# A change to a kernel

A Trainium2 kernel in raw Bass. Each change is traced through the code before it is run; then its result is given, and at the end why.

## The inputs

From the reference program:

~~~python
kernel_name = 'mk_adaln_d1_jaxref_r4_8f7cc7'
_drawn_inputs = setup_inputs
def setup_inputs(seed: int=0):
    np.random.seed(seed)
    _w = jnp.asarray
    def _L0_attn_setup():
        import jax, jax.numpy as jnp
        import numpy as np
        import math
        DIM = 256
        H = 16
        DK = DIM // H
        SEG = 128
        NN = 2
        DIL = 4
        B, L = (2, 2048)
        def _attn(q, k, v):
            scores = jnp.einsum('bshqd,bshkd->bshqk', q, k) / math.sqrt(q.shape[-1])
            a = jax.nn.softmax(scores, axis=-1)
            return jnp.einsum('bshqk,bshkd->bshqd', a, v)
        key = jax.random.key(seed)
        ks = jax.random.split(key, 9)
        scale = 1.0 / math.sqrt(DIM)
        def lin(k):
            return jax.random.normal(k, (DIM, DIM), jnp.float32) * scale
        return {'x': jax.random.normal(ks[0], (B, L, DIM), jnp.float32), 'Wq': lin(ks[1]), 'bq': jnp.zeros((DIM,), jnp.float32), 'Wk': lin(ks[2]), 'bk': jnp.zeros((DIM,), jnp.float32), 'Wv': lin(ks[3]), 'bv': jnp.zeros((DIM,), jnp.float32), 'Wo': lin(ks[4]), 'bo': jnp.zeros((DIM,), jnp.float32)}
    _L0_attn_in = _L0_attn_setup()
    def _L0_ffn_setup():
        import jax, jax.numpy as jnp
        import numpy as np
        B, N, D, E, R, K = (4, 512, 256, 8, 64, 2)
        key = jax.random.key(seed)
        ks = jax.random.split(key, 5)
        scale = 0.02
        return {'x': jax.random.normal(ks[0], (B, N, D), dtype=jnp.float32), 'gate_w': jax.random.normal(ks[1], (D, E), dtype=jnp.float32) * scale, 'Wu': jax.random.normal(ks[2], (E, D, R), dtype=jnp.float32) * scale, 'Wv': jax.random.normal(ks[3], (E, D, R), dtype=jnp.float32) * scale, 'Wo': jax.random.normal(ks[4], (E, R, D), dtype=jnp.float32) * scale}
    _L0_ffn_in = _L0_ffn_setup()
    _L0_c = _w((lambda *s: np.random.randn(*s).astype(np.float32) * 0.05)(8, 256))
    _L0_wmod = _w((lambda *s: np.random.randn(*s).astype(np.float32) * 0.05)(256, 6 * 256) * 256 ** (-0.5))
    _d = {'L0_attn_x': _L0_attn_in['x'], 'L0_attn_Wq': _L0_attn_in['Wq'], 'L0_attn_bq': _L0_attn_in['bq'], 'L0_attn_Wk': _L0_attn_in['Wk'], 'L0_attn_bk': _L0_attn_in['bk'], 'L0_attn_Wv': _L0_attn_in['Wv'], 'L0_attn_bv': _L0_attn_in['bv'], 'L0_attn_Wo': _L0_attn_in['Wo'], 'L0_attn_bo': _L0_attn_in['bo'], 'L0_ffn_gate_w': _L0_ffn_in['gate_w'], 'L0_ffn_Wu': _L0_ffn_in['Wu'], 'L0_ffn_Wv': _L0_ffn_in['Wv'], 'L0_ffn_Wo': _L0_ffn_in['Wo'], 'L0_c': _L0_c, 'L0_wmod': _L0_wmod}
    _x0 = _d['L0_attn_x']
    _d['L0_attn_x'] = jax.random.normal(jax.random.fold_in(jax.random.key(seed), 1), (8, 2048, 256), dtype=_x0.dtype)
    del _x0
    return _d
def setup_inputs(seed=0):
    import zlib
    import numpy as np
    out = dict(_drawn_inputs(seed))
    spreads = {'L0_attn_bq': (0.0, 0.8),
     'L0_attn_bk': (0.0, 0.8),
     'L0_attn_bv': (0.0, 0.1),
     'L0_attn_bo': (0.0, 0.332)}
    factors = {'L0_ffn_gate_w': 8.0, 'L0_ffn_Wu': 8.0, 'L0_ffn_Wv': 8.0, 'L0_ffn_Wo': 8.0}
    for name, (base, spread) in spreads.items():
        noise = np.random.default_rng([zlib.crc32(name.encode()), seed]).standard_normal(out[name].shape)
        drawn = base * np.exp(spread * noise) if base else spread * noise
        out[name] = jnp.asarray(drawn.astype(out[name].dtype))
    for name, factor in factors.items():
        out[name] = (out[name] * factor).astype(out[name].dtype)
    return out
~~~

## The kernel

This version passes the check below. Parts that the changes do not touch are left out, as marked.

~~~python
from contextlib import ExitStack
import concourse.bass as bass
from concourse import mybir
ALU = mybir.AluOpType
ACT = mybir.ActivationFunctionType
AX_X = mybir.AxisListType.X
F32 = mybir.dt.float32
F32R = mybir.dt.float32r
BF16 = mybir.dt.bfloat16
U32 = mybir.dt.uint32
P = 128
DIM = 256
CH = DIM // P
HEADS = 16
DK = DIM // HEADS
HP = HEADS // CH
DIL = 4
ND = P // DIL
NG = 5
NEXP, RANK = 8, 64
ER = NEXP * RANK
EPS = 1e-5
SLOTS = 12
STACK = 6 * DK
ROWS = STACK + 2 * SLOTS
Q_PARTS = [0, 0, 1, 0, 2, 1]
K_PARTS = [0, 1, 0, 2, 0, 1]
VW = DK + 1
RING = 4
PROBS = 4
CONST_LOADS = 32
SILU_READY = 1
GATES_READY = 15
SETUP_V = 42
ONEHOT_READY = 7
SETUP_P = 10
def view(ap, dims):
    return bass.AP(ap.tensor, ap.offset, [ap.ap[0]] + [list(d) for d in dims])
def wait(eng, sem, value):
    if not (isinstance(value, int) and value <= 0):
        eng.wait_ge(sem, value)
def wait_apart(eng, sem, value, passed):
    if not (isinstance(value, int) and value <= 0):
        eng.wait_ge(sem, value)
        eng.sem_inc(passed, 1)
def adaln_block(nc, x, wq, bq, wk, bk, wv, bv, wo, bo, gate_w, w_up, w_gate, w_down, c, wmod, out):
# ... lines 47 to 55 left out
    with ctx:
        def sb(name, shape, dt=F32):
            return ctx.enter_context(nc.sbuf_tensor(name, shape, dt))
        def sem(name):
            return ctx.enter_context(nc.semaphore(name))
        part_scr = nc.dram_tensor("part_scr", [RING, 2, P, 3, CH * 2 * P], BF16, kind="Internal").ap()
        vseg_words = ND * HEADS * VW
        v_scr = nc.dram_tensor("v_scr", [batches * (segs + 4), ND, HEADS * VW], F32, kind="Internal").ap()
        m_scr = nc.dram_tensor("m_scr", [RING, 2, NG, HEADS, 2, P], BF16, kind="Internal").ap()
        g_scr = nc.dram_tensor("g_scr", [batches, 3 * DIM], F32, kind="Internal").ap()
# ... lines 66 to 79 left out
        QS = sb("QS", [P, RING, HP, CH, 2 * P], BF16)
        KS = sb("KS", [P, RING, HP, CH, 2 * P], BF16)
        KD = sb("KD", [P, HP * CH, SLOTS, ND], BF16)
# ... lines 83 to 111 left out
        oT_hi = sb("oT_hi", [P, CH, 2 * P], F32R)
# ... lines 113 to 127 left out
        th = sb("th", [P, ER])
        s_act = sb("s_act", [P, 2, ER])
        y32 = sb("y32", [P, 2, DIM])
        sT_hi = sb("sT_hi", [P, 2, 4, P], F32R)
        sT_lo = sb("sT_lo", [P, 2, 4, P], F32R)
        gtmp = view(x_res[0:batches, 0, 0, 0:1], [(2 * DIM, 2), (1, 2 * DIM)])
        stage = view(KS[:, 0, 0, 0, 0:2 * P].bitcast(F32), [(1, 8192)])
        ps_m = [ctx.enter_context(nc.psum_tensor(f"ps_m{n}", [P, 512], F32)) for n in range(2)]
        ps_s = [ctx.enter_context(nc.psum_tensor(f"ps_s{n}", [P, 512], F32)) for n in range(2)]
        ps_o = [ctx.enter_context(nc.psum_tensor(f"ps_o{n}", [P, 512], F32)) for n in range(2)]
        ps_d = [ctx.enter_context(nc.psum_tensor(f"ps_d{n}", [P, 512], F32)) for n in range(2)]
        lgts = ps_d[0][:, 0:2 * NEXP]
        maxT = [ps_d[i][0:NG * HEADS, 0:P] for i in range(2)]
        const_in = sem("const_in")
        gates_out = sem("gates_out")
        pads_out = sem("pads_out")
        w_ready = sem("w_ready")
        setup_v = sem("setup_v")
        setup_p = sem("setup_p")
        setup_a = sem("setup_a")
        setup_t = sem("setup_t")
        x_loaded = sem("x_loaded")
        res_loaded = sem("res_loaded")
        part_out = [sem("qpart_out"), sem("kpart_out")]
        stack_in = [sem("q_stacked"), sem("k_stacked")]
# ... lines 153 to 160 left out
        oT_done = sem("oT_done")
        attn_done = sem("attn_done")
# ... lines 163 to 175 left out
        qk_evac = sem("qk_evac")
        qk_split = sem("qk_split")
        v_evac = sem("v_evac")
# ... lines 179 to 181 left out
        mT_evac = sem("mT_evac")
# ... lines 183 to 186 left out
        oT_evac = sem("oT_evac")
        oT_split = sem("oT_split")
# ... lines 189 to 201 left out
        s2_done = sem("s2_done")
        s3_done = sem("s3_done")
        sT_evac = sem("sT_evac")
        sT_split = sem("sT_split")
# ... lines 206 to 217 left out
        def on(pair):
            return not isinstance(pair, int) or 0 <= pair < pairs
        def done(pair):
            return min(max(pair + 1, 0), pairs) if isinstance(pair, int) else pair + 1
        def rows_of(t, pair):
            if isinstance(pair, int):
                return t[pair]
            return t[bass.ds(pair, 1)].rearrange("a p i d -> (a p) i d")
        def run_steps(eng, step):
            for p in range(-4, RING):
                step(p, p % RING)
            with eng.Fori(1, pairs // RING - 1) as it:
                for u in range(RING):
                    step(RING * it + u, u)
            for p in range(pairs - RING, pairs + 2):
                step(p, p % RING)
        def seq_of(pair):
            return pair >> seq_shift
        def v_slot(pair):
            return (pair + 2 * seq_of(pair)) * 2 + 2
        @block.sync
        def _(sp):
            loads = 0
            def const_load(dst, src):
                sp.dma_start(dst, src).then_inc(const_in, 16)
                return 1
            def staged(at, n):
                return stage[:, at:at + n]
# ... lines 246 to 282 left out
            def maxima(pair, u, i):
                wait_apart(sp, mT_evac, 2 * pair + i + 1, settled)
                sp.dma_start(m_scr[u, i].rearrange("g h a q -> (g h) a q"), mT[0:NG * HEADS, :, :]).then_inc(m_out, 16)
                wait_apart(sp, m_out, 16 * (2 * pair + i + 1), settled)
                wait_apart(sp, m_in[i], 32 * pair, settled)
                for a in range(2):
                    row = STACK + a * SLOTS + 2 * u + i
                    sp.dma_start(QS[row:row + NG, u, :, :, i * P:(i + 1) * P].rearrange("g j k q -> g (j k) q"),
                                 m_scr[u, i, :, :, a, :]).then_inc(m_in[i], 16)
            def stacks(pair, u, n):
                wait_apart(sp, part_out[n], 16 * (pair + 1), settled)
                wait_apart(sp, ss_done, 16 * (pair - RING + 1), settled)
                wait_apart(sp, stack_in[n], 96 * pair, settled)
                dst = (QS, KS)[n]
                for blk, part in enumerate((Q_PARTS, K_PARTS)[n]):
                    row = 3 * CH * 2 * P
                    src = bass.AP(part_scr.tensor, part_scr[u, n, 0, part, 0:1].offset,
                                  [[row, DK], [DK * row, HP], [1, CH * 2 * P]])
                    sp.dma_start(dst[blk * DK:(blk + 1) * DK, u, :, :, :].rearrange("c j k t -> c j (k t)"),
                                 src).then_inc(stack_in[n], 16)
            def step(p, u):
# ... lines 304 to 314 left out
                if on(p):
                    wait_apart(sp, v_out, 16 * done(p + 1), settled)
                    wait_apart(sp, vblk_done, 2 * p, settled)
                    sp.dma_start(v_dil[:, 1, :], neighbours(v_slot(p) + 1)).then_inc(vdil_in[1], 16)
                if on(p + 1):
                    wait_apart(sp, v_out, 16 * done(p + 2), settled)
                    wait_apart(sp, vblk_done, 2 * p + 1, settled)
                    sp.dma_start(v_dil[:, 0, :], neighbours(v_slot(p + 1))).then_inc(vdil_in[0], 16)
# ... lines 323 to 336 left out
                if on(p + 3):
                    wait_apart(sp, v_out, 16 * (p + 3), settled)
                    wait_apart(sp, v_evac, p + 4, settled)
                    at = v_slot(p + 3)
                    sp.dma_start(
                        bass.AP(v_scr.tensor, at * vseg_words, [[HEADS * VW, ND], [vseg_words, 2], [1, HEADS * VW]]),
                        v_own[0:P:DIL, a, :, :, :].rearrange("p i h w -> p i (h w)")).then_inc(v_out, 16)
            def neighbours(slot):
                return bass.AP(v_scr.tensor, (slot - 2) * vseg_words,
                               [[3 * vseg_words, 2], [HEADS * VW, 2 * ND], [1, HEADS * VW]])
# ... lines 347 to 353 left out
        def _(pe):
            def split_mm(dst, stat, mov, first, last):
                (s_hi, s_lo), (m_hi, m_lo) = stat, mov
                nc.tensor.matmul(dst, s_hi, m_hi, start=first, stop=False)
                nc.tensor.matmul(dst, s_hi, m_lo, start=False, stop=False)
                return nc.tensor.matmul(dst, s_lo, m_hi, start=False, stop=last)
            def w(at, n):
                return w_hi[:, at:at + n], w_lo[:, at:at + n]
# ... lines 362 to 371 left out
            for n, m in enumerate((2, 5)):
                for kk in range(CH):
                    mm = nc.tensor.matmul(ps_d[1][0:batches, n * DIM:(n + 1) * DIM], sT_c[:, kk, :],
                                          mods[:, kk, m * DIM:(m + 1) * DIM], start=(kk == 0), stop=(kk == CH - 1))
            mm.then_inc(setup_t, 1)
            pe.wait_ge(setup_v, SETUP_V)
            pe.wait_ge(setup_p, SETUP_P)
            def bank_left(p, last, *before):
                wait(pe, *last)
                if isinstance(p, int):
                    for use in before:
                        wait(pe, *use)
            def x_transposed(p, u):
                pe.wait_ge(ln1_done, p + 1)
                bank_left(p, (s2_done, 2 * done(p - 5)), (qk_evac, 2 * done(p - 1)))
                for k in range(CH):
                    for i in range(2):
                        mm = nc.tensor.transpose(ps_d[0][:, (2 * k + i) * P:(2 * k + i + 1) * P],
                                                 x_in[:, u % 2, i, k * P:(k + 1) * P], ident[:, :])
                mm.then_inc(xT_done, 1)
            def down(p, i):
                pe.wait_ge(sT_split, 2 * p + 2)
                if i == 0:
                    bank_left(p, (oT_split, done(p + 1)))
                for e in range(4):
                    mm = split_mm(ps_d[1][:, i * DIM:(i + 1) * DIM], (sT_hi[:, i, e, :], sT_lo[:, i, e, :]),
                                  w(4096 + e * DIM, DIM), e == 0, e == 3)
                if i == 1:
                    mm.then_inc(down_done, 1)
            def maxima_transposed(p, i):
                pe.wait_ge(mp_done, 2 * p + i + 1)
                dst = maxT[i]
                if i == 1:
                    bank_left(p, (sT_split, 2 * done(p - 2)), (v_evac, done(p + 2)), (oT_split, done(p - 2)))
                else:
                    bank_left(p, (attn_evac, done(p - 2)), (qk_evac, 2 * done(p + 2)))
                for a in range(2):
                    mm = nc.tensor.transpose(dst[:, a * 64:(a + 1) * 64].bitcast(BF16),
                                             mparts[:, a, :, :].rearrange("p g h -> p (g h)"), identb[:, :])
                mm.then_inc(mT_done, 1)
            def experts_transposed(p, i):
                pe.wait_ge(s3_done, 2 * p + i + 1)
                if i == 0:
                    pe.wait_ge(s1_done, 2 * p + 2)
                else:
                    pe.wait_ge(sT_split, 2 * p + 1)
                for e in range(4):
                    mm = nc.tensor.transpose(ps_d[1][:, e * P:(e + 1) * P], s_act[:, i, e * P:(e + 1) * P],
                                             ident[:, :])
                mm.then_inc(sT_done, 1)
            def project(p, n):
                pe.wait_ge(h_split, p + 1)
                if n == 1:
                    pe.wait_ge(qk_evac, 2 * p + 1)
                for k in range(CH):
                    for kk in range(CH):
                        mm = split_mm(ps_d[0][:, k * 2 * P:(k + 1) * 2 * P],
                                      w(512 * n + kk * DIM + k * P, P),
                                      (h_hi[:, kk, :], h_lo[:, kk, :]), kk == 0, kk == CH - 1)
                mm.then_inc(qkv_done, 1)
            def project_v(p):
                bank_left(p, (mT_evac, 2 * done(p - 3)), (sT_split, 2 * done(p - 5)), (v_evac, p))
                for i in range(2):
                    for kk in range(CH):
                        mm = split_mm(ps_d[1][:, i * DIM:(i + 1) * DIM],
                                      (h_hi[:, kk, i * P:(i + 1) * P], h_lo[:, kk, i * P:(i + 1) * P]),
                                      w(1024 + kk * DIM, DIM), kk == 0, kk == CH - 1)
                mm.then_inc(qkv_done, 1)
            def o_transposed(p):
                pe.wait_ge(osum_done, 2 * p + 2)
                bank_left(p, (v_evac, done(p + 4)), (mT_evac, 2 * done(p + 1)), (sT_split, 2 * done(p - 1)))
                for k in range(CH):
                    for i in range(2):
                        mm = nc.tensor.transpose(
                            ps_d[1][:, (2 * k + i) * P:(2 * k + i + 1) * P],
                            o_sum[:, i, k * HP:(k + 1) * HP, :].rearrange("p h c -> p (h c)"), ident[:, :])
                mm.then_inc(oT_done, 1)
            def project_out(p):
                pe.wait_ge(oT_split, p + 1)
                bank_left(p, (qk_evac, 2 * done(p + 4)), (mT_evac, 2 * done(p + 1)), (s2_done, 2 * done(p - 1)))
                for i in range(2):
                    for kk in range(CH):
                        mm = split_mm(ps_d[0][:, i * DIM:(i + 1) * DIM],
                                      (oT_hi[:, kk, i * P:(i + 1) * P], oT_lo[:, kk, i * P:(i + 1) * P]),
                                      w(1536 + kk * DIM, DIM), kk == 0, kk == CH - 1)
                mm.then_inc(attn_done, 1)
            def g_transposed(p):
                pe.wait_ge(ln2_done, p + 1)
                pe.wait_ge(mT_evac, min(2 * p + 5, 2 * pairs) if isinstance(p, int) else 2 * p + 5)
                for k in range(CH):
                    for i in range(2):
                        mm = nc.tensor.transpose(ps_d[0][:, (2 * k + i) * P:(2 * k + i + 1) * P],
                                                 xn2[:, i, k * P:(k + 1) * P], ident[:, :])
                mm.then_inc(gT_done, 1)
            def gate_logits(p):
                pe.wait_ge(g_evac, p + 1)
                for i in range(2):
                    for kk in range(CH):
                        mm = nc.tensor.matmul(lgts[:, i * NEXP:(i + 1) * NEXP], g32[:, kk, i * P:(i + 1) * P],
                                              gatew[:, kk, :], start=(kk == 0), stop=(kk == CH - 1))
                mm.then_inc(lg_done, 1)
            def experts_up(p, i, n):
                pe.wait_ge(g_split, p + 1)
                if i == 1:
                    pe.wait_ge((s1_done, s2_done)[n], 2 * p + 1)
                elif n == 0:
                    bank_left(p, (y_done, done(p - 1)), (oT_split, p + 1))
                else:
                    pe.wait_ge(lg_read, p + 1)
                for kk in range(CH):
                    mm = split_mm(ps_d[1 - n][:, :],
                                  (g_hi[:, kk, i * P:(i + 1) * P], g_lo[:, kk, i * P:(i + 1) * P]),
                                  w(2048 + 1024 * n + 512 * kk, ER), kk == 0, kk == CH - 1)
                mm.then_inc(uv_done, 1)
            def near_keys(rows, j, k, r):
                return view(KD[0:rows, 2 * j + k, r, 0:1], [(3 * ND, 2), (1, 2 * ND)])
            def scores_for_max(p, u, t):
                i, j = divmod(t, HP)
                if t == 0:
                    pe.wait_ge(stack_in[0], 96 * (p + 1))
                    pe.wait_ge(stack_in[1], 96 * (p + 1))
                    pe.wait_ge(kd_done, min(2 * p + 3, 2 * pairs) if isinstance(p, int) else 2 * p + 3)
                if t == HP:
                    pe.wait_ge(kd_done, 2 * done(p + 1))
                wait(pe, max_done, 16 * p + t - 1)
                bank = ps_m[t % 2]
                own = slice(i * P, (i + 1) * P)
                for k in range(CH):
# ... lines 500 to 502 left out
                    mm = nc.tensor.matmul(bank[:, (2 * k + 1) * P:(2 * k + 2) * P], q,
                                          near_keys(STACK, j, k, 2 * u + i), start=True, stop=True)
                mm.then_inc(sm_done, 1)
            def scores_for_exp(p, u, t):
                i, j = divmod(t, HP)
                if j == 0:
                    pe.wait_ge(m_in[i], 32 * (p + 1))
                wait(pe, exp_done, 16 * p + t - 1)
                bank = ps_s[t % 2]
                own = slice(i * P, (i + 1) * P)
                for k in range(CH):
# ... lines 514 to 516 left out
                    for half in range(2):
                        slot = 2 * u + i + 3 * half
                        mm = nc.tensor.matmul(
                            bank[half * 2 * ND:(half + 1) * 2 * ND, (2 * k + 1) * P:(2 * k + 2) * P],
                            KD[0:ROWS, 2 * j + k, slot:slot + 2, :].rearrange("p s n -> p (s n)"), q,
                            start=True, stop=True)
                mm.then_inc(ss_done, 1)
            def probs_times_v(p, u, t):
                i, j = divmod(t, HP)
                pe.wait_ge(exp_done, 16 * p + t + 1)
                if t == 0:
                    pe.wait_ge(v_evac, p + 1)
                if j == 0:
                    pe.wait_ge(vblk_done, 2 * p + i + 1)
                if t % 2 == 0:
                    wait(pe, norm_done, 8 * p + t // 2 - 1)
                bank = ps_o[t // 2 % 2]
                for k in range(CH):
                    at = (2 * (t % 2) + k) * NG * VW
                    pr = probs[:, t % PROBS, k, :, :]
                    nc.tensor.matmul(bank[:, at:at + 4 * VW], pr[:, 1, :],
                                     v_blk[:, i, k * HP + j, :, :].rearrange("p g w -> p (g w)"),
                                     start=True, stop=True)
                    mm = nc.tensor.matmul(bank[:, at + 4 * VW:at + NG * VW], pr[:, 0, :],
                                          v_own[:, u, i, k * HP + j, :], start=True, stop=True)
                mm.then_inc(av_done, 1)
            def step(p, u):
                for t in range(16):
                    if t == 1 and on(p + 3):
                        x_transposed(p + 3, (u + 3) % RING)
                    if t == 3 and on(p + 3):
                        project(p + 3, 0)
                    if t == 7 and on(p - 1):
                        project_out(p - 1)
                    if t == 9 and on(p + 1):
                        maxima_transposed(p + 1, 0)
                    if t == 10 and on(p - 1):
                        g_transposed(p - 1)
                    if t in (0, 2) and on(p - 2):
                        experts_transposed(p - 2, t // 2)
                    if t == 3 and on(p):
                        maxima_transposed(p, 1)
                    if t == 5 and on(p + 3):
                        project(p + 3, 1)
                    if t == 8 and on(p - 2):
                        down(p - 2, 1)
                    if t == 4 and on(p + 3):
                        project_v(p + 3)
                    if t >= 12 and on(p - 1):
                        experts_up(p - 1, (t - 12) // 2, t % 2)
                    if on(p):
                        scores_for_exp(p, u, t)
                    if on(p + 1):
                        scores_for_max(p + 1, (u + 1) % RING, t)
                    if t >= 2 and on(p):
                        probs_times_v(p, u, t - 2)
                    if t < 2 and on(p - 1):
                        probs_times_v(p - 1, (u + 3) % RING, t + 14)
                    if t == 5 and on(p - 1):
                        o_transposed(p - 1)
                    if t == 7 and on(p - 2):
                        down(p - 2, 0)
                    if t == 11 and on(p - 1):
                        gate_logits(p - 1)
            run_steps(pe, step)
        @block.scalar
        def _(act):
            act.wait_ge(const_in, 16 * CONST_LOADS)
            nc.scalar.activation(sT_c[:, :, :], cT[:, :, :], ACT.Tanh, scale=0.5).then_inc(setup_a, 1)
            act.wait_ge(setup_v, SILU_READY)
            nc.scalar.activation(sT_c[:, :, :], sT_c[:, :, :], ACT.Copy, scale=0.5).then_inc(setup_a, 1)
            act.wait_ge(setup_v, SETUP_V)
            def mod(n, k, pair):
                return modT[:, bass.ds((n * CH + k) * batches + seq_of(pair), 1)]
            def modulated(p, bank, n, full, high):
                for dst in (full, high):
                    for k in range(CH):
                        ins = nc.scalar.activation(dst[:, k, :], ps_d[bank][:, k * 2 * P:(k + 1) * 2 * P],
                                                   ACT.Identity, scale=mod(n, k, p), bias=mod(n + 1, k, p))
                return ins
            def near_copy(p, u, i):
                if i == 0:
                    act.wait_ge(stack_in[1], 96 * (p + 1))
                wait(act, ss_done, 16 * (p - 3) + 8 * i + 8)
                for slot in range((2 * u + i + 2) % 8, SLOTS, 8):
                    src = view(KS[0:STACK, u, 0, 0, i * P:i * P + 1], [(2 * P, HEADS), (DIL, ND)])
                    ins = nc.scalar.activation(KD[0:STACK, :, slot, :], src, ACT.Copy)
                ins.then_inc(kd_done, 1)
            def v_blocks(p, i):
                act.wait_ge(vdil_in[i], 16 * (p + 1))
                wait(act, av_done, 16 * (p - 1) + 8 * i + 8)
                for g in range(4):
                    rows = slice(g * ND, (g + 1) * ND)
                    ins = nc.scalar.activation(
                        v_blk[rows, i, :, g, 0:DK],
                        v_dil[rows, i, :].rearrange("p (h w) -> p h w", h=HEADS)[:, :, 0:DK], ACT.Copy)
                ins.then_inc(vblk_done, 1)
            def exps(p, t):
                act.wait_ge(ss_done, 16 * p + t + 1)
                wait(act, av_done, 16 * p + t - PROBS + 1)
                nc.scalar.activation(probs[:, t % PROBS, :, :, :].rearrange("p k n q -> p (k n q)"),
                                     ps_s[t % 2][:, :], ACT.Exp).then_inc(exp_done, 1)
            def max_evac(p, i):
                act.wait_ge(mT_done, 2 * p + i + 1)
                wait(act, m_out, 16 * (2 * p + i))
                nc.scalar.activation(mT[0:NG * HEADS, :, :].rearrange("p a q -> p (a q)"),
                                     maxT[i].bitcast(BF16), ACT.Copy).then_inc(mT_evac, 1)
            def qk_copy(p, n):
                act.wait_ge(qkv_done, 3 * p + 2 * n + 1)
                wait(act, qk_split, 2 * (p - 1) + n + 1)
                wait(act, part_out[n], 16 * p)
                scale = (0.25, 1.0)[n]
                for k in range(CH):
                    src = ps_d[0][:, k * 2 * P:(k + 1) * 2 * P]
                    nc.scalar.activation(qk32[:, n, k, :], src, ACT.Identity, scale=scale, bias=bqk[:, n, k:k + 1])
                    ins = nc.scalar.activation(parts[:, n, 0, k * 2 * P:(k + 1) * 2 * P], src, ACT.Identity,
                                               scale=scale, bias=bqk[:, n, k:k + 1])
                ins.then_inc(qk_evac, 1)
            def s_copy(p, i):
                act.wait_ge(sT_done, 2 * p + i + 1)
                wait(act, down_done, p)
                nc.scalar.activation(sT_hi[:, i, :, :].rearrange("p e t -> p (e t)"), ps_d[1][:, :],
                                     ACT.Copy).then_inc(sT_evac, 1)
            def tanh_u(p, i):
                act.wait_ge(uv_done, 4 * p + 2 * i + 1)
                wait(act, s1_done, 2 * p + i)
                nc.scalar.activation(th[:, :], ps_d[1][:, :], ACT.Tanh, scale=0.5).then_inc(th_done, 1)
            def step(p, u):
                for t in range(16):
                    if t in (0, 2) and on(p - 2):
                        s_copy(p - 2, t // 2)
                    if t == 1 and on(p + 3):
                        act.wait_ge(xT_done, p + 4)
                        wait(act, qkv_done, 3 * (p + 3))
                        modulated(p + 3, 0, 0, h32, h_hi).then_inc(h_evac, 1)
                    if t == 3 and on(p + 3):
                        qk_copy(p + 3, 0)
                    if t == 3 and on(p):
                        max_evac(p, 1)
                    if t == 5 and on(p + 3):
                        qk_copy(p + 3, 1)
                    if t == 9 and on(p + 1):
                        max_evac(p + 1, 0)
                    if t == 10 and on(p - 1):
                        act.wait_ge(gT_done, p)
                        wait(act, uv_done, 4 * (p - 1))
                        modulated(p - 1, 0, 2, g32, g_hi).then_inc(g_evac, 1)
                    if t in (12, 14) and on(p - 1):
                        tanh_u(p - 1, (t - 12) // 2)
                    if t == 13 and on(p - 1):
                        act.wait_ge(dlt_done, p)
                        nc.scalar.activation(ed[:, :], dlt[:, :], ACT.Exp).then_inc(ed_done, 1)
                    if on(p):
                        exps(p, t)
                    if t == 5 and on(p - 1):
                        act.wait_ge(oT_done, p)
                        wait(act, attn_done, p - 1)
                        nc.scalar.activation(oT_hi[:, :, :].rearrange("p k t -> p (k t)"), ps_d[1][:, :],
                                             ACT.Copy).then_inc(oT_evac, 1)
                    if t == 7 and on(p + 2):
                        near_copy(p + 2, (u + 2) % RING, 1)
                    if t == 6 and on(p):
                        v_blocks(p, 1)
                    if t == 11 and on(p + 1):
                        v_blocks(p + 1, 0)
                    if t == 14 and on(p + 3):
                        near_copy(p + 3, (u + 3) % RING, 0)
            run_steps(act, step)
        @block.vector
        def _(dve):
            setup = [0]
            def setup_inc(ins):
                ins.then_inc(setup_v, 1)
                setup[0] += 1
                dve.wait_ge(setup_v, setup[0])
# ... lines 692 to 733 left out
            assert setup[0] == SETUP_V, setup[0]
            def layer_norm_stats(src, st, mv, ve, free_sem, free_val, own, at, done):
                for i in range(2):
                    nc.vector.bn_stats(st[:, i, :], src(i)).then_inc(own, 1)
                wait_apart(dve, own, at + 2, settled)
                for i in range(2):
                    nc.vector.bn_aggr(mv[:, i, :], st[:, i, :]).then_inc(own, 1)
                dve.wait_ge(own, at + 4)
                wait(dve, free_sem, free_val)
                nc.vector.tensor_scalar(ve[:, :], mv[:, :, 1], EPS, None, ALU.add).then_inc(done, 1)
            def norm1_stats(p, u):
                dve.wait_ge(x_loaded, 16 * (p + 1))
                layer_norm_stats(lambda i: x_in[:, u % 2, i, :], st1, mv1, ve1, rs1_done, p, own_ln1, 4 * p, ln1_var)
            def norm1(p, u):
                dve.wait_ge(rs1_done, p + 1)
                for i in range(2):
                    ins = nc.vector.tensor_scalar(x_in[:, u % 2, i, :], x_in[:, u % 2, i, :], mv1[:, i, 0:1],
                                                  rs1[:, i:i + 1], ALU.subtract, ALU.mult)
                ins.then_inc(ln1_done, 1)
            def max_parts(p, i):
                dve.wait_ge(max_done, 16 * p + 8 * i + 8)
                wait(dve, mT_done, 2 * p + i)
                m = view(mx[:, i, 0, 0, 0:1], [(8, HEADS), (1, 8)])
                nc.vector.tensor_reduce(negm[:, 2, :], m[:, :, 0:4], AX_X, ALU.max, negate=True)
# ... lines 758 to 768 left out
            def maxima(p, t):
                i, j = divmod(t, HP)
                dve.wait_ge(sm_done, 16 * p + t + 1)
                if j == 0:
                    wait(dve, mp_done, 2 * p + i - 1)
                nc.vector.tensor_reduce(mx[:, i, j, :, :].rearrange("p k s -> p (k s)"),
                                        ps_m[t % 2][:, :].rearrange("p (s n) -> p s n", n=ND),
                                        AX_X, ALU.max).then_inc(max_done, 1)
            def normalise(p, n):
                dve.wait_ge(av_done, 16 * p + 2 * n + 2)
                i, jj = divmod(n, 4)
                if jj == 0:
                    wait(dve, osum_done, 2 * p + i)
                bank = ps_o[n % 2]
                r = rsum[:, n % 2, :]
                nc.vector.reciprocal(r, view(bank[:, DK:DK + 1], [(VW, 4 * NG)])).then_inc(own_nm, 1)
                dve.wait_ge(own_nm, 8 * p + n + 1)
                nc.vector.tensor_tensor(o_grp[:, 4 * jj:4 * jj + 4, :, :].rearrange("p h g c -> p (h g) c"),
                                        view(bank[:, 0:1], [(VW, 4 * NG), (1, DK)]),
                                        view(r, [(1, 4 * NG), (0, DK)]), ALU.mult).then_inc(norm_done, 1)
            def v_copy(p, u):
                dve.wait_ge(qkv_done, 3 * p + 2)
                wait(dve, av_done, 16 * (p - 3))
                nc.vector.tensor_tensor(v_own[:, u, :, :, 0:DK],
                                        ps_d[1][:, :].rearrange("p (i h c) -> p i h c", i=2, h=HEADS),
                                        view(bv_bc[:, 0:1], [(0, 2), (DK, HEADS), (1, DK)]),
                                        ALU.add).then_inc(v_evac, 1)
            def attn_out(p, u):
                dve.wait_ge(attn_done, p + 1)
                wait(dve, gT_done, p)
                dve.wait_ge(xb_done, p + 1)
                g = gates[:, u % 2, 0:DIM]
                nc.vector.tensor_tensor(xn2[:, :, :], ps_d[0][:, :].rearrange("p (i d) -> p i d", i=2),
                                        view(g, [(0, 2), (1, DIM)]), ALU.mult).then_inc(attn_evac, 1)
                dve.wait_ge(attn_evac, p + 1)
                nc.vector.tensor_tensor(x_res[:, u % 2, :, :], x_res[:, u % 2, :, :], xn2[:, :, :],
                                        ALU.add).then_inc(x1_done, 1)
            def norm2_stats(p, u):
                dve.wait_ge(x1_done, p + 1)
                layer_norm_stats(lambda i: x_res[:, u % 2, i, :], st2, mv2, ve2, rs2_done, p, own_ln2, 4 * p, ln2_var)
            def norm2(p, u):
                dve.wait_ge(rs2_done, p + 1)
                for i in range(2):
                    ins = nc.vector.tensor_scalar(xn2[:, i, :], x_res[:, u % 2, i, :], mv2[:, i, 0:1],
                                                  rs2[:, i:i + 1], ALU.subtract, ALU.mult)
                ins.then_inc(ln2_done, 1)
            def top_two(p):
                dve.wait_ge(lg_done, p + 1)
                nc.vector.tensor_copy(logits[:, :, :].rearrange("p i e -> p (i e)"),
                                      lgts).then_inc(lg_read, 1)
                wait_apart(dve, lg_read, p + 1, settled)
                for i in range(2):
                    nc.vector.max(top[:, i, :], logits[:, i, :]).then_inc(own_tt, 1)
                dve.wait_ge(own_tt, 9 * p + 2)
                nc.vector.tensor_tensor(dlt[:, :], top[:, :, 1], top[:, :, 0], ALU.subtract).then_inc(dlt_done, 1)
                for i in range(2):
                    nc.vector.max_index(topi[:, i, :], top[:, i, :], logits[:, i, :]).then_inc(own_tt, 1)
                dve.wait_ge(own_tt, 9 * p + 4)
                nc.vector.tensor_copy(topf[:, :, :], topi[:, :, 0:2]).then_inc(own_tt, 1)
            def expert_weights(p):
                dve.wait_ge(ed_done, p + 1)
                nc.vector.tensor_scalar(den[:, :], ed[:, :], 2.0, 2.0, ALU.mult, ALU.add).then_inc(own_tt, 1)
                dve.wait_ge(own_tt, 9 * p + 6)
                nc.vector.reciprocal(wsel[:, 0, :], den[:, :]).then_inc(own_tt, 1)
                dve.wait_ge(own_tt, 9 * p + 7)
                nc.vector.tensor_tensor(wsel[:, 1, :], wsel[:, 0, :], ed[:, :], ALU.mult).then_inc(own_tt, 1)
                dve.wait_ge(own_tt, 9 * p + 8)
                for i in range(2):
                    for n in range(2):
                        ins = nc.vector.tensor_scalar(wone[:, n, i, :], iota8[:, :], topf[:, i, n:n + 1],
                                                      wsel[:, n, i:i + 1], ALU.is_equal, ALU.mult)
                ins.then_inc(own_tt, 1)
                dve.wait_ge(own_tt, 9 * p + 9)
                wait(dve, s3_done, 2 * p)
                nc.vector.tensor_tensor(wexp[:, :, :], wone[:, 0, :, :], wone[:, 1, :, :], ALU.add).then_inc(w_done, 1)
            def gated_u(p, i):
                dve.wait_ge(th_done, 2 * p + i + 1)
                wait(dve, sT_done, 2 * (p - 1) + i + 1)
                nc.vector.scalar_tensor_tensor(out=s_act[:, i, :], in0=th[:, :], scalar=1.0, in1=ps_d[1][:, :],
                                               op0=ALU.add, op1=ALU.mult).then_inc(s1_done, 1)
            def gated_v(p, i):
                dve.wait_ge(s1_done, 2 * p + i + 1)
                dve.wait_ge(uv_done, 4 * p + 2 * i + 2)
                nc.vector.tensor_tensor(s_act[:, i, :], s_act[:, i, :], ps_d[0][:, :], ALU.mult).then_inc(s2_done, 1)
            def experts_out(p, u):
                dve.wait_ge(down_done, p + 1)
                wait(dve, res_done, p)
                nc.vector.tensor_tensor(y32[:, :, :], ps_d[1][:, :].rearrange("p (i d) -> p i d", i=2),
                                        view(gates[:, u % 2, DIM:DIM + 1], [(0, 2), (1, DIM)]),
                                        ALU.mult).then_inc(y_done, 1)
            def low_part(dst, full, high, done):
                nc.vector.tensor_tensor(dst, full, high.bitcast(F32), ALU.subtract).then_inc(done, 1)
            def flat(t):
                return t.rearrange("p k t -> p (k t)")
            def s_low(p, i):
                dve.wait_ge(sT_evac, 2 * p + i + 1)
                low_part(flat(sT_lo[:, i, :, :]), ps_d[1][:, :], flat(sT_hi[:, i, :, :]), sT_split)
            def step(p, u):
                for t in range(16):
                    if t == 0 and on(p - 2):
                        gated_v(p - 2, 1)
                    if t == 0 and on(p):
                        max_parts(p, 1)
                    if t in (0, 2) and on(p - 2):
                        s_low(p - 2, t // 2)
                    if t == 1 and on(p - 1):
                        normalise(p - 1, 7)
                    if t == 3 and on(p + 4):
                        norm1_stats(p + 4, u)
                    if t == 6 and on(p - 1):
                        dve.wait_ge(oT_evac, p)
                        low_part(flat(oT_lo[:, :, :]), ps_d[1][:, :], flat(oT_hi[:, :, :]), oT_split)
                    if t == 6 and on(p + 4):
                        norm1(p + 4, u)
                    if t == 7 and on(p - 1):
                        attn_out(p - 1, u + 1)
                    if t == 8 and on(p + 1):
                        max_parts(p + 1, 0)
                    if t == 8 and on(p - 1):
                        norm2_stats(p - 1, u + 1)
                    if t == 9 and on(p - 1):
                        norm2(p - 1, u + 1)
                    if t == 10 and on(p - 2):
                        experts_out(p - 2, u)
                    if t == 11 and on(p - 1):
                        dve.wait_ge(g_evac, p)
                        low_part(flat(g_lo[:, :, :]), flat(g32[:, :, :]), flat(g_hi[:, :, :]), g_split)
                    if t == 5 and on(p + 3):
                        v_copy(p + 3, (u + 3) % RING)
                    if t == 12 and on(p - 1):
                        top_two(p - 1)
                    if t in (13, 15) and on(p - 1):
                        gated_u(p - 1, (t - 13) // 2)
                    if t == 14 and on(p - 1):
                        gated_v(p - 1, 0)
                        expert_weights(p - 1)
                    if t in (4, 12) and on(p):
                        normalise(p, (t - 4) // 2)
                    if on(p + 1):
                        maxima(p + 1, t)
                    if t >= 5 and t % 2 and t != 11 and on(p):
                        normalise(p, (t - 3) // 2)
            run_steps(dve, step)
        @block.gpsimd
        def _(pool):
            nc.gpsimd.memset(v_blk[:, :, :, :, :], 0.0).then_inc(setup_p, 1)
            nc.gpsimd.memset(onehot[:, :], 0.0).then_inc(setup_p, 1)
            nc.gpsimd.memset(ident[:, :], 0.0).then_inc(setup_p, 1)
            nc.gpsimd.memset(identb[:, :], 0.0).then_inc(setup_p, 1)
            nc.gpsimd.memset(neg_half[:, :], -0.5).then_inc(setup_p, 1)
            pool.wait_ge(setup_p, 5)
# ... lines 920 to 933 left out
            def qk_parts(p, n):
                pool.wait_ge(qk_evac, 2 * p + n + 1)
                x32 = qk32[:, n, :, :].rearrange("p k t -> p (k t)")
                high, mid, low = (parts[:, n, s, :] for s in range(3))
                at = 2 * (2 * p + n)
                nc.gpsimd.tensor_tensor(x32, x32, high, ALU.subtract).then_inc(own_qk, 1)
                wait_apart(pool, own_qk, at + 1, settled)
                nc.gpsimd.tensor_scalar(mid, x32, 1.0, 0.0, ALU.mult, ALU.add).then_inc(own_qk, 1)
                pool.wait_ge(own_qk, at + 2)
                nc.gpsimd.tensor_tensor(low, x32, mid, ALU.subtract).then_inc(qk_split, 1)
            def sum_groups(p, i):
                pool.wait_ge(norm_done, 8 * p + 4 * i + 4)
                wait(pool, oT_done, p)
                at = 2 * (2 * p + i)
                o = o_grp
# ... lines 949 to 956 left out
            def flat(t):
                return t[:, :, :].rearrange("p k t -> p (k t)")
            def expert_weight(p, i):
                pool.wait_ge(s2_done, 2 * p + i + 1)
                pool.wait_ge(w_done, p + 1)
                nc.gpsimd.tensor_tensor(s_act[:, i, :].rearrange("p (e r) -> p e r", e=NEXP),
                                        s_act[:, i, :].rearrange("p (e r) -> p e r", e=NEXP),
                                        view(wexp[:, i, 0:1], [(1, NEXP), (0, RANK)]),
                                        ALU.mult).then_inc(s3_done, 1)
            def last_sum(p, u):
                pool.wait_ge(y_done, p + 1)
                nc.gpsimd.tensor_tensor(x_res[:, u % 2, :, :], x_res[:, u % 2, :, :], y32[:, :, :],
                                        ALU.add).then_inc(res_done, 1)
            def inv_std(ve, rs, var, p, done):
                pool.wait_ge(var, p + 1)
                nc.gpsimd.tensor_tensor(rs[:, :], ve[:, :], neg_half[:, :], ALU.pow).then_inc(done, 1)
            def step(p, u):
                for t in range(16):
                    if t == 0 and on(p - 2):
                        expert_weight(p - 2, 1)
                    if t == 1 and on(p + 3):
                        pool.wait_ge(h_evac, p + 4)
                        wait(pool, qkv_done, 3 * (p + 3))
                        nc.gpsimd.tensor_tensor(flat(h_lo), flat(h32), flat(h_hi).bitcast(F32),
                                                ALU.subtract).then_inc(h_split, 1)
# ... lines 982 to 1002 left out
_INS = ["L0_attn_x", "L0_attn_Wq", "L0_attn_bq", "L0_attn_Wk", "L0_attn_bk", "L0_attn_Wv", "L0_attn_bv",
        "L0_attn_Wo", "L0_attn_bo", "L0_ffn_gate_w", "L0_ffn_Wu", "L0_ffn_Wv", "L0_ffn_Wo", "L0_c", "L0_wmod"]
_OUTS = [((8, 2048, 256), "float32")]
def kernel(**inputs):
# ... lines 1007 to 1012 left out
    for name in _INS:
        a = _np.ascontiguousarray(inputs[name])
        arrays[f"in_{name}_dram"] = a
        args.append(nc.dram_tensor(f"in_{name}_dram", a.shape, _mybir.dt.from_np(a.dtype), kind="ExternalInput").ap())
    for i, (shape, dtype) in enumerate(_OUTS):
        dt = _mybir.dt.from_np(_np.dtype(dtype))
        args.append(nc.dram_tensor(f"out_{i}_dram", shape, dt, kind="ExternalOutput").ap())
# ... lines 1020 to 1024 left out
~~~

## The check

Each version is built for the chip and then run in the instruction-level simulator with its race detector on. The run must end, and the outputs must be finite and agree with the reference within bounds. A version can fail by a data race, a semaphore race, a deadlock, NaN or inf, wrong values, a read of memory that it has not written, or a refusal by the build. The simulator fills memory that was never written with NaN and refuses most reads of bytes that still belong to an earlier tile. The race detector takes semaphore waits and drains, with what follows from them, as order. Queue order serves between TensorE's matmuls and transposes, except in the row-tile case below; on another engine it does not order a compute instruction's write after an earlier compute instruction's read, whatever the distance. It also counts as data races, when nothing orders them, two engines on one PSUM bank and 32-partition quadrant, reads included; two matmuls from different row tiles of one tiling mode into one bank and quadrant; and two Pool instructions in which different Q7 cores both read or both write the same 16 partitions, the cores being counted from each operand's start partition. A wait on an engine's compute instruction covers its earlier compute instructions. Most reads of SBUF or PSUM bytes last written under another tensor's name are refused, padding included.

## Change 1, to the kernel above

~~~diff
--- before.py
+++ after.py
@@ -137,7 +137,7 @@
         ps_o = [ctx.enter_context(nc.psum_tensor(f"ps_o{n}", [P, 512], F32)) for n in range(2)]
         ps_d = [ctx.enter_context(nc.psum_tensor(f"ps_d{n}", [P, 512], F32)) for n in range(2)]
         lgts = ps_d[0][:, 0:2 * NEXP]
-        maxT = [ps_d[i][0:NG * HEADS, 0:P] for i in range(2)]
+        maxT = ps_d[0][0:NG * HEADS, 0:P]
         const_in = sem("const_in")
         gates_out = sem("gates_out")
         pads_out = sem("pads_out")
@@ -400,13 +400,13 @@
                     mm.then_inc(down_done, 1)
             def maxima_transposed(p, i):
                 pe.wait_ge(mp_done, 2 * p + i + 1)
-                dst = maxT[i]
                 if i == 1:
-                    bank_left(p, (sT_split, 2 * done(p - 2)), (v_evac, done(p + 2)), (oT_split, done(p - 2)))
+                    bank_left(p, (qk_evac, 2 * done(p + 3) - (1 if on(p + 3) else 0)),
+                              (s2_done, 2 * done(p - 2)))
                 else:
                     bank_left(p, (attn_evac, done(p - 2)), (qk_evac, 2 * done(p + 2)))
                 for a in range(2):
-                    mm = nc.tensor.transpose(dst[:, a * 64:(a + 1) * 64].bitcast(BF16),
+                    mm = nc.tensor.transpose(maxT[:, a * 64:(a + 1) * 64].bitcast(BF16),
                                              mparts[:, a, :, :].rearrange("p g h -> p (g h)"), identb[:, :])
                 mm.then_inc(mT_done, 1)
             def experts_transposed(p, i):
@@ -422,7 +422,7 @@
             def project(p, n):
                 pe.wait_ge(h_split, p + 1)
                 if n == 1:
-                    pe.wait_ge(qk_evac, 2 * p + 1)
+                    bank_left(p, (mT_evac, 2 * done(p - 3)), (qk_evac, 2 * p + 1))
                 for k in range(CH):
                     for kk in range(CH):
                         mm = split_mm(ps_d[0][:, k * 2 * P:(k + 1) * 2 * P],
@@ -430,7 +430,7 @@
                                       (h_hi[:, kk, :], h_lo[:, kk, :]), kk == 0, kk == CH - 1)
                 mm.then_inc(qkv_done, 1)
             def project_v(p):
-                bank_left(p, (mT_evac, 2 * done(p - 3)), (sT_split, 2 * done(p - 5)), (v_evac, p))
+                bank_left(p, (sT_split, 2 * done(p - 5)), (oT_split, done(p - 4)), (v_evac, p))
                 for i in range(2):
                     for kk in range(CH):
                         mm = split_mm(ps_d[1][:, i * DIM:(i + 1) * DIM],
@@ -439,7 +439,7 @@
                 mm.then_inc(qkv_done, 1)
             def o_transposed(p):
                 pe.wait_ge(osum_done, 2 * p + 2)
-                bank_left(p, (v_evac, done(p + 4)), (mT_evac, 2 * done(p + 1)), (sT_split, 2 * done(p - 1)))
+                bank_left(p, (v_evac, done(p + 4)), (sT_split, 2 * done(p - 1)))
                 for k in range(CH):
                     for i in range(2):
                         mm = nc.tensor.transpose(
@@ -544,8 +544,6 @@
                 for t in range(16):
                     if t == 1 and on(p + 3):
                         x_transposed(p + 3, (u + 3) % RING)
-                    if t == 3 and on(p + 3):
-                        project(p + 3, 0)
                     if t == 7 and on(p - 1):
                         project_out(p - 1)
                     if t == 9 and on(p + 1):
@@ -554,8 +552,8 @@
                         g_transposed(p - 1)
                     if t in (0, 2) and on(p - 2):
                         experts_transposed(p - 2, t // 2)
-                    if t == 3 and on(p):
-                        maxima_transposed(p, 1)
+                    if t == 5 and on(p - 1):
+                        o_transposed(p - 1)
                     if t == 5 and on(p + 3):
                         project(p + 3, 1)
                     if t == 8 and on(p - 2):
@@ -572,8 +570,10 @@
                         probs_times_v(p, u, t - 2)
                     if t < 2 and on(p - 1):
                         probs_times_v(p - 1, (u + 3) % RING, t + 14)
-                    if t == 5 and on(p - 1):
-                        o_transposed(p - 1)
+                    if t == 3 and on(p + 3):
+                        project(p + 3, 0)
+                    if t == 4 and on(p):
+                        maxima_transposed(p, 1)
                     if t == 7 and on(p - 2):
                         down(p - 2, 0)
                     if t == 11 and on(p - 1):
@@ -620,7 +620,7 @@
                 act.wait_ge(mT_done, 2 * p + i + 1)
                 wait(act, m_out, 16 * (2 * p + i))
                 nc.scalar.activation(mT[0:NG * HEADS, :, :].rearrange("p a q -> p (a q)"),
-                                     maxT[i].bitcast(BF16), ACT.Copy).then_inc(mT_evac, 1)
+                                     maxT.bitcast(BF16), ACT.Copy).then_inc(mT_evac, 1)
             def qk_copy(p, n):
                 act.wait_ge(qkv_done, 3 * p + 2 * n + 1)
                 wait(act, qk_split, 2 * (p - 1) + n + 1)
@@ -649,10 +649,11 @@
                         act.wait_ge(xT_done, p + 4)
                         wait(act, qkv_done, 3 * (p + 3))
                         modulated(p + 3, 0, 0, h32, h_hi).then_inc(h_evac, 1)
-                    if t == 3 and on(p + 3):
-                        qk_copy(p + 3, 0)
-                    if t == 3 and on(p):
-                        max_evac(p, 1)
+                    if t == 5 and on(p - 1):
+                        act.wait_ge(oT_done, p)
+                        wait(act, attn_done, p - 1)
+                        nc.scalar.activation(oT_hi[:, :, :].rearrange("p k t -> p (k t)"), ps_d[1][:, :],
+                                             ACT.Copy).then_inc(oT_evac, 1)
                     if t == 5 and on(p + 3):
                         qk_copy(p + 3, 1)
                     if t == 9 and on(p + 1):
@@ -668,11 +669,10 @@
                         nc.scalar.activation(ed[:, :], dlt[:, :], ACT.Exp).then_inc(ed_done, 1)
                     if on(p):
                         exps(p, t)
-                    if t == 5 and on(p - 1):
-                        act.wait_ge(oT_done, p)
-                        wait(act, attn_done, p - 1)
-                        nc.scalar.activation(oT_hi[:, :, :].rearrange("p k t -> p (k t)"), ps_d[1][:, :],
-                                             ACT.Copy).then_inc(oT_evac, 1)
+                    if t == 3 and on(p + 3):
+                        qk_copy(p + 3, 0)
+                    if t == 4 and on(p):
+                        max_evac(p, 1)
                     if t == 7 and on(p + 2):
                         near_copy(p + 2, (u + 2) % RING, 1)
                     if t == 6 and on(p):
@@ -875,7 +875,7 @@
                         normalise(p - 1, 7)
                     if t == 3 and on(p + 4):
                         norm1_stats(p + 4, u)
-                    if t == 6 and on(p - 1):
+                    if t == 5 and on(p - 1):
                         dve.wait_ge(oT_evac, p)
                         low_part(flat(oT_lo[:, :, :]), ps_d[1][:, :], flat(oT_hi[:, :, :]), oT_split)
                     if t == 6 and on(p + 4):
@@ -893,8 +893,6 @@
                     if t == 11 and on(p - 1):
                         dve.wait_ge(g_evac, p)
                         low_part(flat(g_lo[:, :, :]), flat(g32[:, :, :]), flat(g_hi[:, :, :]), g_split)
-                    if t == 5 and on(p + 3):
-                        v_copy(p + 3, (u + 3) % RING)
                     if t == 12 and on(p - 1):
                         top_two(p - 1)
                     if t in (13, 15) and on(p - 1):
@@ -904,6 +902,8 @@
                         expert_weights(p - 1)
                     if t in (4, 12) and on(p):
                         normalise(p, (t - 4) // 2)
+                    if t == 4 and on(p + 3):
+                        v_copy(p + 3, (u + 3) % RING)
                     if on(p + 1):
                         maxima(p + 1, t)
                     if t >= 5 and t % 2 and t != 11 and on(p):
~~~

### Trace

1. Hunks in order.
- `maxT` becomes one view, `ps_d[0][0:80, 0:128]`; half 1 moves from bank `ps_d[1]` to `ps_d[0]`.
- `maxima_transposed(p,1)` waits on `qk_evac` (loop) and `s2_done` (peeled steps), and writes `maxT`.
- `project(p,1)` waits on `mT_evac`; `qk_evac` only in peeled steps.
- `project_v` waits on `sT_split` first; `mT_evac` is dropped, `oT_split` added.
- `o_transposed` drops `mT_evac`.
- PE step: `project(p+3,0)` to late t=3, `maxima_transposed(p,1)` to late t=4, `o_transposed` to early t=5.
- `max_evac` reads `maxT`.
- ACT step: `oT_hi` copy to early t=5, `qk_copy(p+3,0)` after `exps` at t=3, `max_evac(p,1)` after `exps` at t=4.
- DVE step: `oT_lo` split from t=6 to t=5, `v_copy` from t=5 to t=4.

2. Numbers. 8×2048 rows at 256 per pair give pairs=64 (the defining line is left out). In the loop `bank_left` waits only on its first argument; peeled steps are p=-4..3 and 60..65. PE order on `qkv_done` stays Q (t3), V (t4), K (t5): counts 3q+1, 3q+2, 3q+3.

3. Bank `ps_d[0]`, PE writers per step: xT (t1), Q (t3), max1 (t4), K (t5), out (t7), max0 (t9), gT (t10), logits (t11), up (t13, t15).
- Can Q overwrite xT before ACT reads it? `pe.wait_ge(h_split, p + 1)` follows Pool's `h_evac` wait. Ordered.
- Can max1(p) overwrite Q(p+3)? At p=10 the wait is `qk_evac` ≥ 2·14−1 = 27. `qk_copy(13,0)` raises it to 2·13+1 = 27. It matches. At p=60: 2·64−1 = 127 = `qk_copy(63,0)`. At p=61: 128, all copies done, and `s2_done` ≥ 2·60 = 120 is `gated_v(59,1)`, DVE t=0 of step 61, the last reader of the bank. DVE's earlier reads are covered by it. ACT's g modulation is covered through `gate_logits`' `g_evac` wait.
- Can K(p+3) overwrite max1(p)? With q=13: `mT_evac` ≥ 2·done(10) = 22, reached by `max_evac(10,1)` (2·10+2). ACT issues `qk_copy(13,0)` before it, so this wait also covers the Q read. For q≤2 `done` is 0 and the peeled `qk_evac` ≥ 2q+1 applies. At q=3: `mT_evac` ≥ 2.
- `project_out(p−1)`: `qk_evac` ≥ 2·done(p+3) covers `qk_copy(p+3,1)`. In the tail, step 61: `mT_evac` ≥ 2·done(61) = 124 = `max_evac(61,1)`. Closed by the peeled argument.
- max0(p+1) at t9: in the loop `attn_evac`; PE has already seen `qk_evac`. At step −1, `qk_evac` ≥ 6. At step 0 there is no `project_out`: `qk_evac` ≥ 2·done(3) = 8 is `qk_copy(3,1)`, which ACT issues after `max_evac(0,1)`.
- Step 0 start: `x_transposed(3)` after max0(0) of step −1. It waits `s2_done` 0 and `qk_evac` ≥ 6, with `qk_copy(2,1)` at ACT t5, before `max_evac(0,0)` at t9. Is that read ordered? PE's `scores_for_exp(0,·,0)` at t=0 waits `m_in[0]` ≥ 32, which follows SP's `mT_evac` ≥ 1 wait. Ordered.

4. Bank `ps_d[1]`, writers: up (t12, t14), sT (t0, t2), V (t4), oT (t5), down (t7, t8).
- V(q=p+3): `sT_split` ≥ 2·done(p−2) = 2p−2 = `s_low(p−2,1)`, DVE t=2, which follows ACT's `s_copy` through `sT_evac`. Formerly max1 carried this wait.
- Step 0: V(3) waits `v_evac` ≥ 3 = `v_copy(2)`. Step 1: `v_evac` ≥ 4, `oT_split` ≥ done(0) = 1.

5. That last value needs testing. In step 1, `project_v(4)` at t=4 waits `oT_split` ≥ done(4−4) = done(0) = min(max(1,0),64) = 1. Who raises `oT_split`? Only DVE: `if t == 5 and on(p - 1)`: `dve.wait_ge(oT_evac, p)` then `low_part(..., oT_split)`. The first increment is pair 0, in step 1 at t=5.
- It needs `oT_evac` ≥ 1: ACT step 1, t=5, after `act.wait_ge(oT_done, p)` with p=1.
- `oT_done` ≥ 1 comes from `o_transposed(0)`: PE step 1, `if t == 5 and on(p - 1)`.
- In PE's stream, t=4 precedes t=5, so the wait in `project_v(4)` stands before `o_transposed(0)`. That function also waits `v_evac` ≥ done(4) = 5, which is `v_copy(4)`, needing `qkv_done` ≥ 14 from `project_v(4)` itself.
- Is the argument live? Step 1 lies in `range(-4, RING)`, so `p+3` = 4 is a Python int and `bank_left` runs `for use in before: wait(pe, *use)`. `wait` skips only values ≤ 0; 1 is emitted as `wait_ge(oT_split, 1)`.
- Comparison with the removed wait: `maxima_transposed(p,1)` had `(oT_split, done(p - 2))` in step p. With q = p+3 the same pair is q−5; the new line uses q−4 = p−1, the pair whose transpose comes one slot later in the same step.
- The cycle: PE waits `oT_split` ≥ 1, DVE waits `oT_evac` ≥ 1, ACT waits `oT_done` ≥ 1, and `oT_done` is raised by a PE instruction behind the blocked wait. No schedule meets it.

6. Earlier steps: is anything met before step 1, t=4? For q=0..3, done(q−4) = 0, so the wait is skipped.
- Step −3: Q(0) t3, V(0) t4 (no waits; `h_split` ≥ 1 seen by Q), K(0) t5 after `qk_evac` ≥ 1. The setup's use of `ps_d[1]` precedes `setup_v` ≥ 42, whose lines are left out.
- `v_copy(q)` waits `qkv_done` ≥ 3q+2 and `av_done` ≥ 16(q−3). For q=4 this is 16, raised by `probs_times_v(0,·,15)` at PE step 1, t=1. SP's `v_out` read of `v_own` concerns slot reuse four pairs later, beyond the hang.
- Step 0, t=4: max1(0) waits `mp_done` ≥ 2 (DVE t=0) and `qk_evac` ≥ 7 (`qk_copy(3,0)`, ACT after `exps(0,3)`, which needs `ss_done` ≥ 4 from PE t=3). Then `max_evac(0,1)` comes after `exps(0,4)`, which PE t=4 satisfies earlier. No cycle.
- DVE t=4 of step 0: `v_copy(3)` precedes `maxima(1,4)`; V(3) is issued before `scores_for_max(1,·,4)`, which waits `max_done` ≥ 19 from t=2. It progresses.
- K(3) waits `mT_evac` ≥ 2; `max_evac(0,1)` needs `m_out` ≥ 16, from half 0 in step −1. Met.
- `mT` is written after `m_out` as the unchanged wait line states; `mparts` is guarded by `mT_done`.

7. Operands: the transposes write bf16 views of PSUM with even runs (128 elements from word boundaries), partitions 0..79, within one bank. No new memory is allocated. SP's step order and parts of `max_parts` and the score functions are left out; the cycle in step 5 does not rely on them.

8. Weighing. No race appears in steps −4 to 1 before the blocked wait. The wait `oT_split` ≥ 1 in `project_v(4)` cannot be satisfied on any schedule, and it recurs in steps 2, 3 and 60. The forecast is a deadlock at PE step 1, t=4.

Verdict before the run: it deadlocks (chance of passing: 2 in 100).

### Result

The version deadlocked.

~~~text
DeadlockException: Deadlock detected!
simulate(): machine quiescent with 6 timeline(s) still parked — deadlock:
  Core 0: DVE waits for PE, PE waits for DVE.
  The program has branches, so an instruction said to be still to come may never run.
  Core 0: DVE is stuck at I-9264 (EventSemaphore, just before kernel.py:792): qkv_done (Sem122) is 13 and must be >= 14. PE I-1976 (Matmult, kernel.py:359) would add 1, but comes 12 instructions after I-1964, where PE is stuck; 22 more instructions would add to it.
  Core 0: PE is stuck at I-1964 (EventSemaphore, just before kernel.py:357): oT_split (Sem151) is 0 and must be >= 1. DVE I-9269 (TensorTensor, kernel.py:860) would add 1, but comes 3 instructions after I-9264, where DVE is stuck; 11 more instructions would add to it.
  Core 0: PL is stuck at I-11671 (TensorTensor, kernel.py:939): qk_evac (Sem139) is 9 and must be >= 10. ACT I-7266 (Activation, kernel.py:632) would add 1, but comes 9 instructions after I-7253, where ACT is stuck; 14 more instructions would add to it.
  Core 0: ACT is stuck at I-7253 (EventSemaphore, just before kernel.py:617): ss_done (Sem132) is 20 and must be >= 21. PE I-1983 (Matmult, kernel.py:519) would add 1, but comes 18 instructions after I-1964, where PE is stuck; 171 more instructions would add to it.
  Core 0: SP is stuck at I-294 (EventSemaphore, just before kernel.py:285): mT_evac (Sem145) is 3 and must be >= 4. ACT I-7257 (Activation, kernel.py:622) would add 1, but comes 3 instructions after I-7253, where ACT is stuck; 20 more instructions would add to it.
~~~

## Trying a fix

Step 5 found it: in `project_v(4)` PE is stuck at `oT_split` 0, must be >= 1, ahead of its own `o_transposed(0)`; DVE's `qkv_done` 13, must be >= 14, is that blocked V. The wait must name the previous transpose, `done(p - 5)`.

~~~diff
--- before.py
+++ after.py
@@ -431,5 +431,5 @@
                 mm.then_inc(qkv_done, 1)
             def project_v(p):
-                bank_left(p, (sT_split, 2 * done(p - 5)), (oT_split, done(p - 4)), (v_evac, p))
+                bank_left(p, (sT_split, 2 * done(p - 5)), (oT_split, done(p - 5)), (v_evac, p))
                 for i in range(2):
                     for kk in range(CH):
~~~

`project_v(4)` now skips `oT_split`; `project_v(5)` asks for 1, raised in step 1, and `project_v(63)` for 59, raised in step 59. The pair transposed later in the same step is guarded by `o_transposed` waiting on `v_evac`. The loop keeps its `sT_split` wait. The remaining risk is a cycle through left-out SP or Pool order, since K now follows `o_transposed` and `max_evac(p, 1)`; the printed order shows none. Chance of passing: 87 in 100.

The patched version passed the check.

The pass confirms that no cycle or race is left, also through the left-out SP and Pool lines; the patched version was not run on a chip. The patch cures the fault and gives up nothing. The new argument itself adds no order: `sT_split` ≥ 2·`done(p - 5)` already implies it, since DVE runs `s_low(p - 5, 1)` after that pair's `oT_split`. So the try's "must name the previous transpose" is too strict: leaving the `oT_split` argument out would keep the same order. No other printed line needs mending.

## Why change 1 failed

The rule comes from the code: an in-order queue must not wait for a count whose increment depends on an instruction behind that wait. Before the change, the argument stood as `(oT_split, done(p - 2))` in `maxima_transposed`, for the peeled steps alone, and named a split of the previous step.

A chip would hang too (not run): the Trainium skill, "Debugging Trainium Hangs", lists unsatisfiable semaphore waits as a cause of hangs.

The trace in hindsight. Step 5 decided it: the argument is live in a peeled step and one pair off from the removed wait.

One line of step 5 is false as to where the engines stop: "DVE waits `oT_evac` ≥ 1, ACT waits `oT_done` ≥ 1". DVE parks earlier, in `v_copy(4)` on `qkv_done` ≥ 14, and ACT in `exps(1, 4)` on `ss_done` ≥ 21. The reported cycle is PE and DVE alone; the longer chain is a true dependency that is never reached.

Step 2's pairs=64 and step 6's setup ordering rested on left-out lines. The patched version passed with no race reported, which bears out step 6.

To carry over. When a bank wait moves to a function called with another pair offset (`p` to `p + 3`), recompute its count so that it names the last use that must be over, and check that this increment depends on no instruction behind the wait in the same queue. Evaluate the arguments that only peeled steps use with the first real pair numbers.
